# A change to a kernel

A Trainium2 kernel in raw Bass. Each change is traced through the code before it is run; then its result is given, and at the end why.

## The inputs

From the reference program:

~~~python
kernel_name = 'mk_prb_d1_jaxref_r4_24a59b'
_drawn_inputs = setup_inputs
def setup_inputs(seed: int=0):
    np.random.seed(seed)
    _w = jnp.asarray
    def _L0_attn_setup():
        import jax, jax.numpy as jnp
        import numpy as np
        H = 16
        key = jax.random.key(seed)
        ks = jax.random.split(key, 7)
        B, L, D, d = (1, 256, 256, 256 // H)
        s = 0.02
        return {'x': jax.random.normal(ks[0], (B, L, D), jnp.float32), 'Wq': jax.random.normal(ks[1], (D, D), jnp.float32) * s, 'Wk': jax.random.normal(ks[2], (D, D), jnp.float32) * s, 'Wv': jax.random.normal(ks[3], (D, D), jnp.float32) * s, 'Wo': jax.random.normal(ks[4], (D, D), jnp.float32) * s, 'gw': jax.random.normal(ks[5], (1, d), jnp.float32) * s, 'sw': jax.random.normal(ks[6], (1, d), jnp.float32) * s}
    _L0_attn_in = _L0_attn_setup()
    def _L0_ffn_setup():
        import jax, jax.numpy as jnp
        import numpy as np
        def _bitlinear(x, w_latent):
            scale = jax.lax.stop_gradient(jnp.clip(jnp.mean(jnp.abs(w_latent), axis=1, keepdims=True), 1e-05, None))
            tern = jnp.clip(jnp.round(w_latent / scale), -1.0, 1.0)
            w = w_latent + jax.lax.stop_gradient(tern - w_latent)
            return x @ (w * scale).T
        key = jax.random.key(seed)
        ks = jax.random.split(key, 6)
        dim, hidden, rank = (256, 1024, 16)
        B, S = (4, 1024)
        x = jax.random.normal(ks[0], (B, S, dim), dtype=jnp.float32)
        w_fc = 0.02 * jax.random.normal(ks[1], (hidden, dim), dtype=jnp.float32)
        w_proj = 0.02 * jax.random.normal(ks[2], (dim, hidden), dtype=jnp.float32)
        u = 0.02 * jax.random.normal(ks[3], (hidden, rank), dtype=jnp.float32)
        v = 0.02 * jax.random.normal(ks[4], (rank, dim), dtype=jnp.float32)
        fast_b = jax.random.normal(ks[5], (rank, rank), dtype=jnp.float32)
        gate = jnp.float32(0.05)
        return {'x': x, 'fast_b': fast_b, 'w_fc': w_fc, 'w_proj': w_proj, 'u': u, 'v': v, 'gate': gate}
    _L0_ffn_in = _L0_ffn_setup()
    _d = {'L0_attn_x': _L0_attn_in['x'], 'L0_attn_Wq': _L0_attn_in['Wq'], 'L0_attn_Wk': _L0_attn_in['Wk'], 'L0_attn_Wv': _L0_attn_in['Wv'], 'L0_attn_Wo': _L0_attn_in['Wo'], 'L0_attn_gw': _L0_attn_in['gw'], 'L0_attn_sw': _L0_attn_in['sw'], 'L0_ffn_fast_b': _L0_ffn_in['fast_b'], 'L0_ffn_w_fc': _L0_ffn_in['w_fc'], 'L0_ffn_w_proj': _L0_ffn_in['w_proj'], 'L0_ffn_u': _L0_ffn_in['u'], 'L0_ffn_v': _L0_ffn_in['v'], 'L0_ffn_gate': _L0_ffn_in['gate']}
    _x0 = _d['L0_attn_x']
    _d['L0_attn_x'] = jax.random.normal(jax.random.fold_in(jax.random.key(seed), 1), (8, 1024, 256), dtype=_x0.dtype)
    del _x0
    return _d
def setup_inputs(seed=0):
    import zlib
    import numpy as np
    out = dict(_drawn_inputs(seed))
    spreads = {}
    factors = {'L0_attn_Wq': 4.262,
     'L0_attn_Wk': 4.38,
     'L0_attn_Wv': 4.216,
     'L0_attn_Wo': 4.226,
     'L0_attn_gw': 8.0,
     'L0_attn_sw': 4.544,
     'L0_ffn_fast_b': 8.0,
     'L0_ffn_u': 8.0,
     'L0_ffn_v': 8.0,
     'L0_ffn_w_fc': 8.0}
    for name, (base, spread) in spreads.items():
        noise = np.random.default_rng([zlib.crc32(name.encode()), seed]).standard_normal(out[name].shape)
        drawn = base * np.exp(spread * noise) if base else spread * noise
        out[name] = jnp.asarray(drawn.astype(out[name].dtype))
    for name, factor in factors.items():
        out[name] = (out[name] * factor).astype(out[name].dtype)
    return out
~~~

## The kernel

This version passes the check below. Parts that the changes do not touch are left out, as marked.

~~~python
from contextlib import ExitStack
import numpy as np
import concourse.bass as bass
from concourse import mybir
F32 = mybir.dt.float32
F32R = mybir.dt.float32r
F16 = mybir.dt.float16
I32 = mybir.dt.int32
ALU = mybir.AluOpType
ACT = mybir.ActivationFunctionType
AX = mybir.AxisListType
P = 128
B, L, D = 8, 1024, 256
H, HD = 16, 16
HID = 1024
RANK = 16
KT = D // P
HT = HID // P
UNIT = 256
CH = UNIT // P
NU = L // UNIT
PAIRS = H // 2
LOGITS = D + RANK
# ... lines 24 to 32 stand in the diff
    return not isinstance(b, int) or 0 <= b < B
def upto(b, u, per_unit, k):
    return (b * NU + u) * per_unit + k + 1
def started(value):
    return not isinstance(value, int) or value > 0
def gated_attention_ternary_ffn(nc, x, w_qk, w_qkvz_t, wo_t, gates, low_rank, w_fc, w_proj, shapes, out):
    x_v = x.rearrange("b l d -> (b l) d").rearrange("(t c p) d -> t p c d", c=CH, p=P)
    out_v = out.rearrange("b l d -> (b l) d").rearrange("(t c p) d -> t p c d", c=CH, p=P)
    with ExitStack() as ctx:
        def sb(name, shape, dt=F32):
            return ctx.enter_context(nc.sbuf_tensor(name, shape, dt))
        def psum(name):
            return ctx.enter_context(nc.psum_tensor(name, [P, 512], F32))
        def sem(name):
            return ctx.enter_context(nc.semaphore(name))
        shapes_sb = sb("shapes_sb", [P, 3 * P + KT * H])
        ident_sb = shapes_sb[:, 0:P]
# ... lines 50 to 56 stand in the diff
        wtok_l = sb("wtok_l", [P, KT, WTOK], F32R)
        wo_stage = sb("wo_stage", [P, KT, D])
# ... lines 59 to 89 left out
        xn = sb("xn", [P, 2, CH, D])
        xt_h = sb("xt_h", [P, NU, CH, KT, P], F32R)
# ... lines 92 to 103 stand in the diff
        log_den = sb("log_den", [P, CH, H])
        before = sb("before", [P, 2, CH, H])
# ... lines 106 to 109 left out
        write = sb("write", [P, 2, CH, H])
        decay_out = sb("decay_out", [P, CH, H])
# ... lines 112 to 118 stand in the diff
        attn_h = sb("attn_h", [P, 2, CH, KT, P], F32R)
# ... lines 120 to 123 left out
        sq_l = sb("sq_l", [P, 4, 512], F32R)
# ... lines 125 to 133 stand in the diff
        rank_nat = y_both[:, 0:2].rearrange("p g c n -> p (g c n)").rearrange("p (t n) -> p t n", t=HT)
        front_a = psum("front_a")
        front_b = psum("front_b")
        score_bank = [psum("score_a"), psum("score_b")]
        attn_bank = psum("attn_bank")
# ... lines 139 to 142 left out
        z_l_done = sem("z_l_done")
        x_loaded = [sem(f"x_loaded{i}") for i in range(NU)]
        heads_loaded = sem("heads_loaded")
# ... lines 146 to 149 left out
        zeroed = sem("zeroed")
# ... lines 151 to 154 left out
        wtok_h_done = sem("wtok_h_done")
# ... lines 156 to 164 left out
        xn_done = sem("xn_done")
# ... lines 166 to 178 stand in the diff
        log_den_done = sem("log_den_done")
        before_step = sem("before_step")
        log_c_done = sem("log_c_done")
# ... lines 182 to 186 left out
        decay_t_done = sem("decay_t_done")
        v_pad_done = sem("v_pad_done")
        score_full = sem("score_full")
        mask_done = sem("mask_done")
        values_done = sem("values_done")
        attn_full = sem("attn_full")
# ... lines 193 to 210 left out
        PE_HEAD_SUM, PE_SMALL, PE_RANK = 1, 2, 3
# ... lines 212 to 217 stand in the diff
            flat = v_pad[:, par, c].rearrange("p h x -> p (h x)")[:, first * 2 * HD:(first + count) * 2 * HD]
            return flat.rearrange("p (g s e) -> p g s e", s=4, e=HD)[:, :, 0:4:3, :]
        block = ctx.enter_context(nc.Block())
        @block.sync
        def _(sp):
            def load(b, u):
                if not exists(b):
                    return
                if started(upto(b, u, 1, 0) - NU):
                    sp.wait_ge(y_out_done, upto(b, u, 1, 0) - NU)
                sp.dma_start(x_sb[:, u], x_v[b * NU + u]).then_inc(x_loaded[u], 16)
            def store(b, u):
                if not exists(b):
# ... lines 231 to 247 stand in the diff
                for u in range(NU):
# ... lines 249 to 252 left out
            for par in range(2):
                sp.wait_ge(stored[par], 16 * B * NU // 2)
        @block.gpsimd
        def _(pool):
# ... lines 257 to 278 left out
            def values_and_decay(b, u):
# ... lines 280 to 287 left out
                for c in range(CH):
                    if c == CH - 1:
                        pool.wait_ge(decay_out_done, upto(b, u, 1, 0))
                        if started(upto(b, u, FILLS, GCT) - FILLS):
                            pool.wait_ge(front_full, upto(b, u, FILLS, GCT) - FILLS)
                    val = vg[:, par, c, 0:D].rearrange("p (g s e) -> p g s e", s=2, e=HD)
                    fac = heads_bc(write[:, par, c], HD).rearrange("p (g s) e -> p g s e", s=2)
                    nc.gpsimd.tensor_tensor(v_heads(par, c, 0, H), val, fac, ALU.mult).then_inc(v_pad_done, 1)
# ... lines 296 to 298 left out
            def diagonal_state(b, u, c):
                if not exists(b):
                    return
# ... lines 302 to 308 stand in the diff
                    return
                pb, pu = unit_after(b, u, -2)
# ... lines 311 to 316 left out
                nc.gpsimd.tensor_tensor(attn_l[:, u % 2, c], attn[:, c], attn_h[:, u % 2, c].bitcast(F32),
                                        ALU.subtract).then_inc(attn_l_done, 1)
# ... lines 319 to 366 left out
        def _(act):
            def filled(b, u, fill):
                act.wait_ge(front_full, upto(b, u, FILLS, fill))
                return front_a if fill in FRONT_A else front_b
            def rstd_guess(b, u):
                if not exists(b):
                    return
                par = u % 2
                act.wait_ge(ln_ready, upto(b, u, 1, 0))
                nc.scalar.activation(log_var[:, par], var_eps[:, par], ACT.Ln).then_inc(log_var_done, 1)
                act.wait_ge(log_var_done, upto(b, u, 1, 0))
                nc.scalar.activation(guess[:, par], log_var[:, par], ACT.Exp, scale=-0.5).then_inc(guess_done, 1)
            def xt_high(b, u):
                if not exists(b):
                    return
                bank = filled(b, u, XT)
                pb, pu = unit_after(b, u, -NU)
                if exists(pb):
# ... lines 385 to 407 stand in the diff
                act.wait_ge(vg_done, upto(b, u, CH, CH - 1))
                pb, pu = unit_after(b, u, -1)
# ... lines 410 to 413 left out
            def gate_log(b, u):
# ... lines 415 to 417 left out
                pb, pu = unit_after(b, u, -1)
                if exists(pb):
# ... lines 420 to 456 stand in the diff
                act.wait_ge(log_c_done, upto(b, u, 1, 0))
# ... lines 458 to 461 left out
            def decay_transposed(b, u):
                if not exists(b):
                    return
                bank = filled(b, u, GCT)
# ... lines 466 to 470 left out
            def squares(b, u, q):
                if not exists(b):
                    return
                n = q % 2
                act.wait_ge(hid_full, upto(b, u, 4, q))
                nc.scalar.activation(relu[:, n], hid_bank[n][:], ACT.Relu).then_inc(relu_done, 1)
                if started(upto(b, u, 4, q) - 2):
                    act.wait_ge(sq_l_done, upto(b, u, 4, q) - 2)
                act.wait_ge(relu_done, upto(b, u, 4, q))
                for i in range(2):
                    half = slice(i * UNIT, (i + 1) * UNIT)
                    last = nc.scalar.activation(sq[:, n, half], relu[:, n, half], ACT.Square,
                                                scale=fc_scale[:, 0, 2 * q + i:2 * q + i + 1])
# ... lines 484 to 505 stand in the diff
                for t in range(tiles):
                    last = nc.scalar.activation(scratch[:, t], nat[:, t], ACT.Abs, accum_out=scales[:, 0, t:t + 1])
                last.then_inc(abs_sums_done, 1)
# ... lines 509 to 515 stand in the diff
                                     ACT.Copy).then_inc(ffn_taken, 1)
            def rank_high(i):
                act.wait_ge(ffn_fill, RANK_FILL[i] + 1)
                nc.scalar.activation(rank_w[:, 512 * i:512 * i + 512], score_bank[i][:],
                                     ACT.Copy).then_inc(ffn_taken, 1)
            def proj_taken(i):
                act.wait_ge(ffn_fill, PROJ_FILL[i] + 1)
                nc.scalar.activation(wproj_t[:, 2 * i:2 * i + 2, :],
                                     proj_banks[i][:].rearrange("p (t n) -> p t n", t=2),
                                     ACT.Copy).then_inc(ffn_taken, 1)
            def set_up():
# ... lines 527 to 531 left out
                act.wait_ge(abs_sums_done, 1)
# ... lines 533 to 553 stand in the diff
                fc_taken(2)
# ... lines 555 to 557 left out
            act.dma_start(qk_nat, w_qk.rearrange("w (t p) n -> p w t n", p=P)).then_inc(heads_loaded, 16)
            act.dma_start(gates_sb[:], gates.rearrange("g p t -> p g t")).then_inc(heads_loaded, 16)
            act.dma_start(fc_nat, w_fc.rearrange("(t p) n -> p t n", p=P)).then_inc(fc_loaded, 16)
            act.dma_start(pj_nat, w_proj.rearrange("(t p) n -> p t n", p=P)).then_inc(proj_loaded, 16)
# ... lines 562 to 572 left out
        def _(dve):
            steps = [0]
            def count(ins):
                steps[0] += 1
                ins.then_inc(setup_v, 1)
# ... lines 578 to 640 left out
            def set_up():
# ... lines 642 to 644 left out
                waits_for_stats(*first)
# ... lines 646 to 653 stand in the diff
# ... lines 654 to 661 left out
# ... lines 662 to 676 stand in the diff
# ... lines 677 to 735 left out
            def xt_low(b, u):
                if not exists(b):
                    return
# ... lines 739 to 756 stand in the diff
# ... lines 757 to 764 left out
            def sums_before(b, u):
                if not exists(b):
                    return
                par = u % 2
# ... lines 769 to 815 left out
            def mask(b, u, c, g):
# ... lines 817 to 825 stand in the diff
                if not exists(b):
                    return
                par = u % 2
                dve.wait_ge(attn_full, upto(b, u, CH, c))
# ... lines 830 to 865 left out
            def slot(b, u):
# ... lines 867 to 880 stand in the diff
# ... lines 881 to 907 left out
# ... lines 908 to 914 stand in the diff
# ... lines 915 to 952 left out
            def set_up():
# ... lines 954 to 974 stand in the diff
# ... lines 975 to 981 left out
            def tokens_t(b, u):
                if not exists(b):
# ... lines 984 to 1059 stand in the diff
                mm(cum, ones[:], before[:, u % 2].rearrange("p c h -> p (c h)"), start=False, stop=True)
                pe.wait_ge(z3_done, upto(b, u, 1, 0))
                for c in range(CH):
                    last = nc.tensor.transpose(front_a[:, CH * H + c * P:CH * H + c * P + P], z3[:, c], ident_sb)
                last.then_inc(front_full, 1)
# ... lines 1065 to 1071 stand in the diff
                        at = (c * KT + t) * P
                        last = nc.tensor.transpose(front_b[:, at:at + P], decay_rep[:, c, t * P:t * P + P], ident_sb)
                last.then_inc(front_full, 1)
            def scores(b, u, c, g):
# ... lines 1076 to 1088 stand in the diff
                    return
                par = u % 2
                pe.wait_ge(v_pad_done, upto(b, u, CH, c))
# ... lines 1092 to 1110 stand in the diff
                    return
                pe.wait_ge(q_t_done, upto(b, u, 1, 0))
# ... lines 1113 to 1119 stand in the diff
                if not exists(b):
                    return
                bank = hid_bank[q % 2]
                if started(upto(b, u, 4, q) - 2):
                    pe.wait_ge(relu_done, upto(b, u, 4, q) - 2)
                pe.wait_ge(z_l_done, upto(b, u, 1, 0))
                for i in range(2):
                    j = 2 * q + i
                    place = bank[:, i * UNIT:(i + 1) * UNIT]
                    for t in range(KT):
                        for part in (xt_h, xt_l):
                            mm(place, wfc_t[:, t, j * P:j * P + P], part[:, u, :, t],
                               start=(t == 0 and part is xt_h), stop=False)
                    last = mm(place, rank_w[:, j * P:j * P + P], z_stack[:, u], start=False, stop=True)
                last.then_inc(hid_full, 1)
            def projected(b, u, q):
                if not exists(b):
                    return
                if q == 0:
                    pb, pu = unit_after(b, u, -1)
                    if exists(pb):
                        pe.wait_ge(y_scaled_done, upto(pb, pu, 1, 0))
                pe.wait_ge(sq_l_done, upto(b, u, 4, q))
                for i in range(2):
                    for c in range(CH):
                        for n, part in enumerate((sq_h, sq_l)):
                            at = i * UNIT + c * P
                            last = mm(y_bank[:, c * D:(c + 1) * D], part[:, q, at:at + P], wproj_t[:, 2 * q + i],
                                      start=(q == i == c == n == 0), stop=False, skip_group_check=True)
                last.then_inc(proj_done, 1)
            def attn_projected(b, u):
                if not exists(b):
                    return
                par = u % 2
# ... lines 1154 to 1162 left out
            def slot(b, u):
# ... lines 1164 to 1197 stand in the diff
                tokens_t(*after)
# ... lines 1199 to 1246 left out
~~~

## The check

Each version is built for the chip and then run in the instruction-level simulator with its race detector on. The run must end, and the outputs must be finite and agree with the reference within bounds. A version can fail by a data race, a semaphore race, a deadlock, NaN or inf, wrong values, a read of memory that it has not written, or a refusal by the build. The simulator fills memory that was never written with NaN and refuses most reads of bytes that still belong to an earlier tile. The race detector takes semaphore waits and drains, with what follows from them, as order. Queue order serves between TensorE's matmuls and transposes, except in the row-tile case below; on another engine it does not order a compute instruction's write after an earlier compute instruction's read, whatever the distance. It also counts as data races, when nothing orders them, two engines on one PSUM bank and 32-partition quadrant, reads included; two matmuls from different row tiles of one tiling mode into one bank and quadrant; and two Pool instructions in which different Q7 cores both read or both write the same 16 partitions, the cores being counted from each operand's start partition. A wait on an engine's compute instruction covers its earlier compute instructions. Most reads of SBUF or PSUM bytes last written under another tensor's name are refused, padding included.

## Change 1, to the kernel above

~~~diff
--- before.py
+++ after.py
@@ -24,9 +24,11 @@
 VG = LOGITS + 2 * H
 WTOK = 2 * D + VG
 EPS = 1e-5
-(XT, QK0, VG0, QK1, VG1, KS0, QS0, CUM, QT, KS1, QS1, GCT) = range(12)
-FILLS = 12
-FRONT_A = (XT, VG0, VG1, CUM, QS0, QS1)
+(XT, QT, KP, VG0, KT_, VG1, CUM, GCT) = range(8)
+FILLS = 8
+FRONT_A = (XT, KP, KT_, CUM)
+PART = 4
+STACK_DMAS = 2 * PART
 def unit_after(b, u, k):
     return b + (u + k) // NU, (u + k) % NU
 def exists(b):
@@ -50,7 +52,7 @@
         causal_sb = shapes_sb[:, P:2 * P]
         same_head_sb = shapes_sb[:, 2 * P:3 * P]
         head_of_sb = shapes_sb[:, 3 * P:].rearrange("p (t h) -> p t h", t=KT)
-        ident16 = sb("ident16", [P, P], F16)
+        state_mask = sb("state_mask", [P, P])
         ones = sb("ones", [P, P])
         w_stage = sb("w_stage", [P, KT, WTOK])
         wtok_h = sb("wtok_h", [P, KT, WTOK], F32R)
@@ -92,12 +94,13 @@
         z3 = sb("z3", [P, CH, P])
         z_stack = sb("z_stack", [P, NU, CH * P], F32R)
         xt_l = sb("xt_l", [P, NU, CH, KT, P], F32R)
-        qk = sb("qk", [P, 2, CH, 2 * D])
+        k_tok = sb("k_tok", [P, 2, CH, D])
         vg = sb("vg", [P, 2, CH, VG])
-        parts = sb("parts", [P, CH, 2 * H, 4, HD], F16)
-        k_stack = sb("k_stack", [P, 2, CH, PAIRS, P], F16)
-        q_diag = sb("q_diag", [P, 2, CH, PAIRS, 2, P], F16)
-        q_t = sb("q_t", [P, 2, CH, KT, P])
+        q16 = sb("q16", [P, 2, KT, UNIT], F16)
+        k16 = sb("k16", [P, 2, KT, UNIT], F16)
+        k_stack = sb("k_stack", [P, 2, PAIRS, UNIT], F16)
+        q_diag = sb("q_diag", [P, 2, PAIRS, 2, UNIT], F16)
+        q_t = sb("q_t", [P, 2, KT, UNIT])
         exp_neg = sb("exp_neg", [P, CH, 2 * H])
         gate_den = sb("gate_den", [P, CH, H])
         write_den = sb("write_den", [P, CH, H])
@@ -112,7 +115,7 @@
         decay_rep = sb("decay_rep", [P, CH, D])
         decay_t = sb("decay_t", [P, 2, CH, KT, P])
         v_pad = sb("v_pad", [P, 2, CH, H, 2 * HD])
-        masked = sb("masked", [P, 4, 512])
+        masked = sb("masked", [P, CH, 4, 512])
         state = sb("state", [P, KT, P])
         state_diag = sb("state_diag", [P, KT, P])
         attn = sb("attn", [P, CH, KT, P])
@@ -125,9 +128,9 @@
         y_both = sb("y_both", [P, 4, CH, D])
         y_scaled, y_out = y_both[:, 0:2], y_both[:, 2:4]
         fc_nat = relu_sq[:].rearrange("p g n -> p (g n)").rearrange("p (t n) -> p t n", t=HT)
-        pj_nat = masked[:].rearrange("p g n -> p (g n)").rearrange("p (t n) -> p t n", t=KT)
+        pj_nat = masked[:, 1].rearrange("p g n -> p (g n)").rearrange("p (t n) -> p t n", t=KT)
         qk_nat = y_both[:, 0:2]
-        fc_below = k_stack[:, 1].rearrange("p c g n -> p (c g n)").rearrange("p (t n) -> p t n", t=HT)
+        fc_below = k_stack[:, 1].rearrange("p g n -> p (g n)").rearrange("p (t n) -> p t n", t=HT)
         spare = y_both[:, 2:4].rearrange("p g c n -> p (g c n)").bitcast(F16)
         fc_abs = spare.rearrange("p (t n) -> p t n", t=HT)
         pj_below = spare.rearrange("p (t n) -> p t n", t=KT)
@@ -166,13 +169,14 @@
         front_full = sem("front_full")
         xt_h_done = sem("xt_h_done")
         xt_l_done = sem("xt_l_done")
-        qk_done = sem("qk_done")
         vg_done = sem("vg_done")
-        part_h_done = sem("part_h_done")
-        part_l_done = sem("part_l_done")
-        parts_done = sem("parts_done")
-        k_stack_done = sem("k_stack_done")
-        q_diag_done = sem("q_diag_done")
+        k_tok_done = sem("k_tok_done")
+        q16_h_done = sem("q16_h_done")
+        q16_l_done = sem("q16_l_done")
+        k16_h_done = sem("k16_h_done")
+        k16_l_done = sem("k16_l_done")
+        q_stacked = [sem("q_stacked_even"), sem("q_stacked_odd")]
+        k_stacked = [sem("k_stacked_even"), sem("k_stacked_odd")]
         q_t_done = sem("q_t_done")
         exp_neg_done = sem("exp_neg_done")
         dens_done = sem("dens_done")
@@ -212,6 +216,11 @@
         fc_banks = [hid_bank[0], hid_bank[1], y_bank, attn_bank]
         proj_banks = [hid_bank[0], hid_bank[1], attn_bank, y_bank]
         FC_FILL, RANK_FILL, PROJ_FILL, SCALE_ROW_FILL, FFN_FILLS = (0, 3, 4, 5), (1, 2), (6, 7, 8, 9), 10, 11
+        def stacked_upto(b, u):
+            return (b * (NU // 2) + u // 2 + 1) * 16 * STACK_DMAS
+        def by_lane(ap, t):
+            cols = ap[:, t, 0:2 * D].rearrange("p (w g s e) -> p w g s e", g=4, s=2, e=HD)
+            return cols.rearrange("p w g s e -> p w s e g")
         def heads_bc(ap, n):
             return ap.unsqueeze(len(ap.shape)).to_broadcast([*ap.shape, n])
         def v_heads(par, c, first, count):
@@ -231,17 +240,53 @@
                     return
                 sp.wait_ge(y_out_done, upto(b, u, 1, 0))
                 sp.dma_start(out_v[b * NU + u], y_out[:, u % 2]).then_inc(stored[u % 2], 16)
+            def stack_queries(b, u):
+                if not exists(b):
+                    return
+                par = u % 2
+                sp.wait_ge(q16_l_done, upto(b, u, 1, 0))
+                pb, pu = unit_after(b, u, -2)
+                if exists(pb):
+                    sp.wait_ge(score_full, upto(pb, pu, 4 * CH, 4 * CH - 1))
+                if isinstance(b, int) and b == 0 and u < 2:
+                    sp.wait_ge(zeroed, 5)
+                for s in range(2):
+                    for n, part in enumerate((0, 1, 0, 1)):
+                        rows = slice(64 * s + HD * n, 64 * s + HD * (n + 1))
+                        sp.dma_start(q_diag[rows, par, :, s, :],
+                                     q16[64 * s:64 * s + 64, part]).then_inc(q_stacked[par], 16)
+            def stack_keys(b, u):
+                if not exists(b):
+                    return
+                par = u % 2
+                sp.wait_ge(k16_l_done, upto(b, u, 1, 0))
+                pb, pu = unit_after(b, u, -2)
+                if exists(pb):
+                    sp.wait_ge(score_full, upto(pb, pu, 4 * CH, 4 * CH - 1))
+                for s in range(2):
+                    for n, part in enumerate((0, 0, 1, 1)):
+                        rows = slice(64 * s + HD * n, 64 * s + HD * (n + 1))
+                        sp.dma_start(k_stack[rows, par],
+                                     k16[64 * s:64 * s + 64, part]).then_inc(k_stacked[par], 16)
             def slot(b, u):
+                nxt = unit_after(b, u, 1)
+                stack_queries(*nxt)
+                stack_keys(*nxt)
                 load(*unit_after(b, u, 3))
                 store(*unit_after(b, u, -1))
             load(0, 0)
             sp.dma_start(shapes_sb[:], shapes).then_inc(heads_loaded, 16)
+            for s in range(2):
+                lanes = shapes[:, 2 * P:3 * P].rearrange("(g s e) n -> s e g n", g=4, s=2)[s]
+                sp.dma_start(state_mask[64 * s:64 * s + 64, :], lanes).then_inc(heads_loaded, 16)
             sp.dma_start(w_stage[:, :, 0:2 * D + LOGITS],
                          w_qkvz_t.rearrange("(t p) n -> p t n", p=P)).then_inc(tokens_w_loaded, 16)
             sp.dma_start(low_rank_sb[:], low_rank).then_inc(tokens_w_loaded, 16)
             sp.dma_start(wo_stage[:], wo_t.rearrange("(t p) n -> p t n", p=P)).then_inc(wo_loaded, 16)
             load(0, 1)
             load(0, 2)
+            stack_queries(0, 0)
+            stack_keys(0, 0)
             for u in range(NU):
                 slot(0, u)
             with sp.Fori(1, B - 1) as b:
@@ -302,7 +347,7 @@
                 pool.wait_ge(state_done, upto(b, u, CH, c))
                 if (u, c) != (NU - 1, CH - 1):
                     nc.gpsimd.tensor_tensor(state_diag[:], state[:],
-                                            same_head_sb.unsqueeze(1).to_broadcast([P, KT, P]),
+                                            state_mask[:].unsqueeze(1).to_broadcast([P, KT, P]),
                                             ALU.mult).then_inc(state_diag_done, 1)
             def attn_parts(b, u, c):
                 if not exists(b):
@@ -385,23 +430,46 @@
                     act.wait_ge(hid_full, upto(pb, pu, 4, 3))
                 nc.scalar.activation(xt_h[:, u], bank[:].rearrange("p (c t n) -> p c t n", c=CH, t=KT),
                                      ACT.Copy).then_inc(xt_h_done, 1)
-            def projected(b, u, c):
-                if not exists(b):
-                    return
-                par = u % 2
-                bank = filled(b, u, [QK0, QK1][c])
+            def query_t(b, u):
+                if not exists(b):
+                    return
+                bank = filled(b, u, QT)
+                pb, pu = unit_after(b, u, -1)
+                if exists(pb):
+                    act.wait_ge(q_stacked[1 - u % 2], stacked_upto(pb, pu))
+                nc.scalar.activation(q16[:, 0], bank[:].rearrange("p (t n) -> p t n", t=KT),
+                                     ACT.Copy).then_inc(q16_h_done, 1)
                 pb, pu = unit_after(b, u, -2)
                 if exists(pb):
                     act.wait_ge(attn_full, upto(pb, pu, CH, CH - 1))
+                nc.scalar.activation(q_t[:, u % 2], bank[:].rearrange("p (t n) -> p t n", t=KT),
+                                     ACT.Copy).then_inc(q_t_done, 1)
+            def keys(b, u):
+                if not exists(b):
+                    return
+                bank = filled(b, u, KP)
+                pb, pu = unit_after(b, u, -2)
+                if exists(pb):
+                    act.wait_ge(attn_full, upto(pb, pu, CH, CH - 1))
+                nc.scalar.activation(k_tok[:, u % 2], bank[:].rearrange("p (c n) -> p c n", c=CH),
+                                     ACT.Copy).then_inc(k_tok_done, 1)
+            def keys_high(b, u):
+                if not exists(b):
+                    return
+                bank = filled(b, u, KT_)
+                pb, pu = unit_after(b, u, -1)
+                if exists(pb):
+                    act.wait_ge(k_stacked[1 - u % 2], stacked_upto(pb, pu))
+                nc.scalar.activation(k16[:, 0], bank[:].rearrange("p (t n) -> p t n", t=KT),
+                                     ACT.Copy).then_inc(k16_h_done, 1)
+            def values_gates(b, u, c):
+                if not exists(b):
+                    return
+                bank = filled(b, u, [VG0, VG1][c])
+                pb, pu = unit_after(b, u, -2)
+                if exists(pb):
                     act.wait_ge(v_pad_done, upto(pb, pu, CH, CH - 1))
-                nc.scalar.activation(qk[:, par, c], bank[:], ACT.Copy).then_inc(qk_done, 1)
-                pb, pu = unit_after(b, u, -1)
-                if exists(pb):
-                    act.wait_ge(front_full, upto(pb, pu, FILLS, QS1))
-                nc.scalar.activation(parts[:, c, :, 0, :], bank[:].rearrange("p (h e) -> p h e", e=HD),
-                                     ACT.Copy).then_inc(part_h_done, 1)
-                bank = filled(b, u, [VG0, VG1][c])
-                nc.scalar.activation(vg[:, par, c], bank[:, 0:VG], ACT.Copy).then_inc(vg_done, 1)
+                nc.scalar.activation(vg[:, u % 2, c], bank[:, 0:VG], ACT.Copy).then_inc(vg_done, 1)
             def gate_exp(b, u):
                 if not exists(b):
                     return
@@ -420,37 +488,11 @@
                     act.wait_ge(front_full, upto(pb, pu, FILLS, CUM))
                     act.wait_ge(before_step, upto(pb, pu, 2, 1))
                 nc.scalar.activation(log_den[:], gate_den[:], ACT.Ln).then_inc(log_den_done, 1)
-            def keys_stacked(b, u, c):
-                if not exists(b):
-                    return
-                bank = filled(b, u, [KS0, KS1][c])
-                pb, pu = unit_after(b, u, -2)
-                if exists(pb):
-                    act.wait_ge(score_full, upto(pb, pu, 4 * CH, 4 * CH - 1))
-                nc.scalar.activation(k_stack[:, u % 2, c], bank[:].bitcast(F16).rearrange("p (g n) -> p g n", g=PAIRS),
-                                     ACT.Copy).then_inc(k_stack_done, 1)
-            def queries_stacked(b, u, c):
-                if not exists(b):
-                    return
-                bank = filled(b, u, [QS0, QS1][c])
-                if isinstance(b, int) and b == 0 and u < 2:
-                    act.wait_ge(zeroed, 5)
-                for half in range(2):
-                    rows = slice(64 * half, 64 * half + 64)
-                    nc.scalar.activation(q_diag[rows, u % 2, c, :, half, :],
-                                         bank[rows].bitcast(F16).rearrange("p (g n) -> p g n", g=PAIRS),
-                                         ACT.Copy).then_inc(q_diag_done, 1)
             def z_high(b, u):
                 if not exists(b):
                     return
                 bank = filled(b, u, CUM)
                 nc.scalar.activation(z_stack[:, u], bank[:, CH * H:CH * H + CH * P], ACT.Copy).then_inc(z_h_done, 1)
-            def query_t(b, u):
-                if not exists(b):
-                    return
-                bank = filled(b, u, QT)
-                nc.scalar.activation(q_t[:, u % 2], bank[:].rearrange("p (c t n) -> p c t n", c=CH, t=KT),
-                                     ACT.Copy).then_inc(q_t_done, 1)
             def decay_exp(b, u):
                 if not exists(b):
                     return
@@ -484,22 +526,20 @@
                 last.then_inc(sq_done, 1)
             def slot(b, u):
                 nxt, prev, after = unit_after(b, u, 1), unit_after(b, u, -1), unit_after(b, u, 2)
-                projected(*nxt, 0)
+                query_t(*nxt)
+                keys(*nxt)
                 squares(*prev, 0)
-                projected(*nxt, 1)
+                values_gates(*nxt, 0)
+                squares(*prev, 1)
+                keys_high(*nxt)
+                values_gates(*nxt, 1)
                 gate_exp(*nxt)
-                keys_stacked(*nxt, 0)
                 gate_log(*nxt)
-                queries_stacked(*nxt, 0)
-                squares(*prev, 1)
                 squares(*prev, 2)
                 rstd_guess(*after)
+                z_high(*nxt)
                 decay_exp(*nxt)
-                z_high(*nxt)
-                query_t(*nxt)
                 squares(*prev, 3)
-                keys_stacked(*nxt, 1)
-                queries_stacked(*nxt, 1)
                 decay_transposed(*nxt)
                 xt_high(*after)
             def abs_sums(nat, tiles, scales, scratch):
@@ -509,7 +549,10 @@
             def token_weights_high():
                 for t in range(KT):
                     act.wait_ge(setup_v, V_W_STAGE - KT + 1 + t)
-                    nc.scalar.activation(wtok_h[:, t], w_stage[:, t], ACT.Copy).then_inc(wtok_h_done, 1)
+                    nc.scalar.activation(wtok_h[:, t, 0:2 * D].rearrange("p (w s e g) -> p w s e g", s=2, e=HD, g=4),
+                                         by_lane(w_stage, t), ACT.Copy)
+                    nc.scalar.activation(wtok_h[:, t, 2 * D:], w_stage[:, t, 2 * D:],
+                                         ACT.Copy).then_inc(wtok_h_done, 1)
             def fc_taken(i):
                 act.wait_ge(ffn_fill, FC_FILL[i] + 1)
                 nc.scalar.activation(wfc_t[:, i // 2, 512 * (i % 2):512 * (i % 2) + 512], fc_banks[i][:],
@@ -533,21 +576,19 @@
                 abs_sums(pj_nat, KT, pj_scale, pj_below)
                 xt_high(*first)
                 token_weights_high()
-                projected(*first, 0)
-                projected(*first, 1)
+                query_t(*first)
+                keys(*first)
+                values_gates(*first, 0)
+                keys_high(*first)
+                values_gates(*first, 1)
                 gate_exp(*first)
-                keys_stacked(*first, 0)
                 gate_log(*first)
-                queries_stacked(*first, 0)
                 fc_taken(0)
                 rstd_guess(*second)
+                z_high(*first)
                 decay_exp(*first)
-                z_high(*first)
-                query_t(*first)
                 rank_high(0)
                 rank_high(1)
-                keys_stacked(*first, 1)
-                queries_stacked(*first, 1)
                 fc_taken(1)
                 decay_transposed(*first)
                 xt_high(*second)
@@ -646,8 +687,7 @@
                 moments_of(*first)
                 scalars_of(*first)
                 refine_rstd(*first)
-                dve.wait_ge(heads_loaded, 16 * 3)
-                nc.vector.tensor_copy(ident16[:], ident_sb)
+                dve.wait_ge(heads_loaded, 16 * 5)
                 head_scales()
                 dve.wait_ge(abs_sums_done, 1)
                 scales_of(fc_scale, D)
@@ -662,15 +702,20 @@
                 xt_low(*first)
                 for t in range(KT):
                     dve.wait_ge(wtok_h_done, t + 1)
-                    count(nc.vector.tensor_tensor(wtok_l[:, t], w_stage[:, t], wtok_h[:, t].bitcast(F32), ALU.subtract))
+                    lanes = "p (w s e g) -> p w s e g"
+                    nc.vector.tensor_tensor(wtok_l[:, t, 0:2 * D].rearrange(lanes, s=2, e=HD, g=4), by_lane(w_stage, t),
+                                            wtok_h[:, t, 0:2 * D].bitcast(F32).rearrange(lanes, s=2, e=HD, g=4),
+                                            ALU.subtract)
+                    count(nc.vector.tensor_tensor(wtok_l[:, t, 2 * D:], w_stage[:, t, 2 * D:],
+                                                  wtok_h[:, t, 2 * D:].bitcast(F32), ALU.subtract))
                 assert steps[0] == V_WTOK
                 rank_weights()
-                qk_parts(*first, 0)
+                queries_low(*first)
+                keys_low(*first)
                 dve.wait_ge(below_done, 1)
                 ternary(fc_nat, HT, fc_scale, fc_below)
                 assert steps[0] == V_FC_TERNARY
                 dens(*first)
-                qk_parts(*first, 1)
                 sums_before(*first)
                 stats_of(*second)
                 waits_for_stats(*second)
@@ -739,18 +784,18 @@
                 dve.wait_ge(xt_h_done, upto(b, u, 1, 0))
                 nc.vector.tensor_tensor(xt_l[:, u], front_a[:].rearrange("p (c t n) -> p c t n", c=CH, t=KT),
                                         xt_h[:, u].bitcast(F32), ALU.subtract).then_inc(xt_l_done, 1)
-            def qk_parts(b, u, c):
-                if not exists(b):
-                    return
-                src = qk[:, u % 2, c].rearrange("p (h e) -> p h e", e=HD)
-                dve.wait_ge(part_h_done, upto(b, u, CH, c))
-                nc.vector.tensor_tensor(parts[:, c, :, 2, :], src, parts[:, c, :, 0, :],
-                                        ALU.subtract).then_inc(part_l_done, 1)
-                dve.wait_ge(part_l_done, upto(b, u, CH, c))
-                q, k = parts[:, c, 0:H], parts[:, c, H:2 * H]
-                nc.vector.tensor_copy(q[:, :, 1::2, :], q[:, :, 0::2, :])
-                nc.vector.tensor_copy(k[:, :, 3, :], k[:, :, 0, :])
-                nc.vector.tensor_copy(k[:, :, 1, :], k[:, :, 2, :]).then_inc(parts_done, 1)
+            def queries_low(b, u):
+                if not exists(b):
+                    return
+                dve.wait_ge(q16_h_done, upto(b, u, 1, 0))
+                nc.vector.tensor_tensor(q16[:, 1], front_b[:].rearrange("p (t n) -> p t n", t=KT), q16[:, 0],
+                                        ALU.subtract).then_inc(q16_l_done, 1)
+            def keys_low(b, u):
+                if not exists(b):
+                    return
+                dve.wait_ge(k16_h_done, upto(b, u, 1, 0))
+                nc.vector.tensor_tensor(k16[:, 1], front_a[:].rearrange("p (t n) -> p t n", t=KT), k16[:, 0],
+                                        ALU.subtract).then_inc(k16_l_done, 1)
             def dens(b, u):
                 if not exists(b):
                     return
@@ -817,9 +862,9 @@
                 if not exists(b):
                     return
                 dve.wait_ge(score_full, upto(b, u, 4 * CH, 4 * c + g))
-                if started(upto(b, u, 2 * CH, 2 * c + g // 2) - 2):
-                    dve.wait_ge(values_done, upto(b, u, 2 * CH, 2 * c + g // 2) - 2)
-                nc.vector.tensor_tensor(masked[:, g].rearrange("p (h n) -> p h n", h=4),
+                if started(upto(b, u, CH, c) - CH):
+                    dve.wait_ge(values_done, upto(b, u, CH, c) - CH)
+                nc.vector.tensor_tensor(masked[:, c, g].rearrange("p (h n) -> p h n", h=4),
                                         score_bank[g % 2][:].rearrange("p (h n) -> p h n", h=4),
                                         causal_sb.unsqueeze(1).to_broadcast([P, 4, P]), ALU.mult).then_inc(mask_done, 1)
             def chunk_out(b, u, c):
@@ -867,14 +912,14 @@
                 nxt, prev, after = unit_after(b, u, 1), unit_after(b, u, -1), unit_after(b, u, 2)
                 mask(b, u, 0, 0)
                 mask(b, u, 0, 1)
+                queries_low(*nxt)
                 mask(b, u, 0, 2)
                 mask(b, u, 0, 3)
-                qk_parts(*nxt, 0)
                 stats_of(*after)
                 split_squares(*prev, 0)
-                qk_parts(*nxt, 1)
+                keys_low(*nxt)
+                chunk_out(b, u, 0)
                 dens(*nxt)
-                chunk_out(b, u, 0)
                 waits_for_stats(*after)
                 mask(b, u, 1, 0)
                 moments_of(*after)
@@ -908,7 +953,7 @@
         def _(pe):
             mm = nc.tensor.matmul
             def head_products():
-                pe.wait_ge(heads_loaded, 16 * 3)
+                pe.wait_ge(heads_loaded, 16 * 5)
                 pe.wait_ge(setup_v, V_ROW_MAX)
                 mm(score_bank[0][:, 0:2 * KT], same_head_sb, row_max[:].rearrange("p w t -> p (w t)"),
                    start=True, stop=True).then_inc(setup_pe, 1)
@@ -954,21 +999,19 @@
                 first, second = (0, 0), (0, 1)
                 head_products()
                 pe.wait_ge(setup_v, V_WTOK)
-                project(*first, 0)
-                project(*first, 1)
-                stack_keys(*first, 0)
-                stack_queries(*first, 0)
+                queries_t(*first)
+                keys(*first)
+                values_gates(*first, 0)
+                keys_t(*first)
+                values_gates(*first, 1)
                 pe.wait_ge(setup_v, V_FC_TERNARY)
                 fc_weights(0)
                 rank_weights(0)
                 rank_weights(1)
                 fc_weights(1)
                 cumulate(*first)
-                queries_t(*first)
                 fc_weights(2)
                 fc_weights(3)
-                stack_keys(*first, 1)
-                stack_queries(*first, 1)
                 decay_rows(*first)
                 tokens_t(*second)
                 pe.wait_ge(setup_v, V_PJ_TERNARY)
@@ -984,76 +1027,66 @@
                     return
                 pb, pu = unit_after(b, u, -1)
                 if exists(pb):
-                    pe.wait_ge(q_diag_done, upto(pb, pu, 2 * CH, 3))
+                    pe.wait_ge(log_c_done, upto(pb, pu, 1, 0))
+                    pe.wait_ge(z_l_done, upto(pb, pu, 1, 0))
                 for c in range(CH):
                     pe.wait_ge(xn_done, upto(b, u, CH, c))
                     for t in range(KT):
                         at = (c * KT + t) * P
                         last = nc.tensor.transpose(front_a[:, at:at + P], xn[:, u % 2, c, t * P:t * P + P], ident_sb)
                 last.then_inc(front_full, 1)
-            def token_product(bank, u, c, cols, width):
+            def token_product(place, u, c, cols, width, first, final):
                 n = 0
                 for t in range(KT):
                     for lhs, rhs in ((xt_h, wtok_h), (xt_h, wtok_l), (xt_l, wtok_h)):
-                        last = mm(bank[:, 0:width], lhs[:, u, c, t], rhs[:, t, cols:cols + width],
-                                  start=(n == 0), stop=(n == 3 * KT - 1))
+                        last = mm(place, lhs[:, u, c, t], rhs[:, t, cols:cols + width],
+                                  start=(first and n == 0), stop=(final and n == 3 * KT - 1), skip_group_check=True)
                         n += 1
                 return last
-            def project(b, u, c):
+            def queries_t(b, u):
                 if not exists(b):
                     return
                 pe.wait_ge(xt_l_done, upto(b, u, 1, 0))
+                pb, pu = unit_after(b, u, -1)
+                if exists(pb):
+                    pe.wait_ge(decay_t_done, upto(pb, pu, 1, 0))
+                for o in range(KT):
+                    n = 0
+                    for t in range(KT):
+                        for w, xs in ((wtok_h, xt_h), (wtok_l, xt_h), (wtok_h, xt_l)):
+                            last = mm(front_b[:, o * UNIT:(o + 1) * UNIT], w[:, t, o * P:o * P + P], xs[:, u, :, t],
+                                      start=(o == n == 0), stop=(n == 3 * KT - 1), skip_group_check=True)
+                            n += 1
+                last.then_inc(front_full, 1)
+            def keys(b, u):
+                if not exists(b):
+                    return
+                pe.wait_ge(xt_l_done, upto(b, u, 1, 0))
+                for c in range(CH):
+                    last = token_product(front_a[:, c * D:(c + 1) * D], u, c, D, D, c == 0, True)
+                last.then_inc(front_full, 1)
+            def values_gates(b, u, c):
+                if not exists(b):
+                    return
                 if c == 0:
-                    pb, pu = unit_after(b, u, -1)
-                    if exists(pb):
-                        pe.wait_ge(decay_t_done, upto(pb, pu, 1, 0))
+                    pe.wait_ge(q16_l_done, upto(b, u, 1, 0))
+                    pe.wait_ge(q_t_done, upto(b, u, 1, 0))
                 else:
-                    pe.wait_ge(part_h_done, upto(b, u, CH, 0))
-                token_product(front_b, u, c, 0, 2 * D).then_inc(front_full, 1)
-                if c == 1:
                     pe.wait_ge(vg_done, upto(b, u, CH, 0))
-                token_product(front_a, u, c, 2 * D, VG).then_inc(front_full, 1)
-            def stack_keys(b, u, c):
-                if not exists(b):
-                    return
-                bank = front_b[:].bitcast(F16)
-                pe.wait_ge(parts_done, upto(b, u, CH, c))
-                if c == 0:
-                    pe.wait_ge(part_h_done, upto(b, u, CH, 1))
-                else:
-                    pe.wait_ge(q_t_done, upto(b, u, 1, 0))
-                for g in range(PAIRS):
-                    last = nc.tensor.transpose(bank[:, g * P:g * P + P],
-                                               parts[:, c, H + 2 * g:H + 2 * g + 2].rearrange("p h s e -> p (h s e)"),
-                                               ident16[:])
-                last.then_inc(front_full, 1)
-            def stack_queries(b, u, c):
-                if not exists(b):
-                    return
-                bank = front_a[:].bitcast(F16)
-                if c == 0:
-                    pe.wait_ge(vg_done, upto(b, u, CH, 1))
-                else:
-                    pe.wait_ge(log_c_done, upto(b, u, 1, 0))
-                    pe.wait_ge(z_l_done, upto(b, u, 1, 0))
-                for g in range(PAIRS):
-                    last = nc.tensor.transpose(bank[:, g * P:g * P + P],
-                                               parts[:, c, 2 * g:2 * g + 2].rearrange("p h s e -> p (h s e)"),
-                                               ident16[:])
-                last.then_inc(front_full, 1)
-            def queries_t(b, u):
-                if not exists(b):
-                    return
-                pe.wait_ge(k_stack_done, upto(b, u, CH, 0))
-                for c in range(CH):
-                    for t in range(KT):
-                        at = (c * KT + t) * P
-                        last = nc.tensor.transpose(front_b[:, at:at + P], qk[:, u % 2, c, t * P:t * P + P], ident_sb)
+                token_product(front_b[:, 0:VG], u, c, 2 * D, VG, True, True).then_inc(front_full, 1)
+            def keys_t(b, u):
+                if not exists(b):
+                    return
+                pe.wait_ge(k_tok_done, upto(b, u, 1, 0))
+                for t in range(KT):
+                    for c in range(CH):
+                        at = t * UNIT + c * P
+                        last = nc.tensor.transpose(front_a[:, at:at + P], k_tok[:, u % 2, c, t * P:t * P + P], ident_sb)
                 last.then_inc(front_full, 1)
             def cumulate(b, u):
                 if not exists(b):
                     return
-                pe.wait_ge(q_diag_done, upto(b, u, 2 * CH, 1))
+                pe.wait_ge(k16_l_done, upto(b, u, 1, 0))
                 pe.wait_ge(before_step, upto(b, u, 2, 0))
                 cum = front_a[:, 0:CH * H]
                 mm(cum, causal_sb, log_den[:].rearrange("p c h -> p (c h)"), start=True, stop=False)
@@ -1065,7 +1098,7 @@
             def decay_rows(b, u):
                 if not exists(b):
                     return
-                pe.wait_ge(k_stack_done, upto(b, u, CH, 1))
+                pe.wait_ge(vg_done, upto(b, u, CH, 1))
                 pe.wait_ge(decay_rep_done, upto(b, u, 1, 0))
                 for c in range(CH):
                     for t in range(KT):
@@ -1076,13 +1109,15 @@
                 if not exists(b):
                     return
                 par = u % 2
-                pe.wait_ge(k_stack_done, upto(b, u, CH, c))
-                pe.wait_ge(q_diag_done, upto(b, u, 2 * CH, 2 * c + 1))
+                if (c, g) == (0, 0):
+                    pe.wait_ge(q_stacked[par], stacked_upto(b, u))
+                    pe.wait_ge(k_stacked[par], stacked_upto(b, u))
                 if started(upto(b, u, 4 * CH, 4 * c + g) - 2):
                     pe.wait_ge(mask_done, upto(b, u, 4 * CH, 4 * c + g) - 2)
                 for i in range(2):
-                    last = mm(score_bank[g % 2][:, i * 2 * P:(i + 1) * 2 * P], k_stack[:, par, c, 2 * g + i],
-                              q_diag[:, par, c, 2 * g + i].rearrange("p s n -> p (s n)"), start=True, stop=True)
+                    last = mm(score_bank[g % 2][:, i * 2 * P:(i + 1) * 2 * P],
+                              k_stack[:, par, 2 * g + i, c * P:(c + 1) * P],
+                              q_diag[:, par, 2 * g + i, :, c * P:(c + 1) * P], start=True, stop=True)
                 last.then_inc(score_full, 1)
             def state_update(b, u, c):
                 if not exists(b):
@@ -1092,19 +1127,22 @@
                 if started(upto(b, u, CH, c) - 1):
                     pe.wait_ge(attn_done, upto(b, u, CH, c) - 1)
                 for t in range(KT):
-                    mm(attn_bank[:, (2 + t) * P:(3 + t) * P], qk[:, par, c, D + t * P:D + t * P + P],
+                    mm(attn_bank[:, (2 + t) * P:(3 + t) * P], k_tok[:, par, c, t * P:t * P + P],
                        v_heads(par, c, t * H // KT, H // KT), start=(t == 0), stop=False, skip_group_check=True)
-            def values(b, u, c, half):
+            def values(b, u, c):
                 if not exists(b):
                     return
                 par = u % 2
-                pe.wait_ge(mask_done, upto(b, u, 4 * CH, 4 * c + 2 * half + 1))
-                for odd in range(2):
-                    for q in range(4):
-                        h = 2 * q + odd
-                        last = mm(attn_bank[32 * q:32 * q + 32, half * P:half * P + P], v_pad[:, par, c, 8 * half + h],
-                                  masked[:, 2 * half + h // 4, (h % 4) * P:(h % 4 + 1) * P],
-                                  start=False, stop=False, skip_group_check=True)
+                pe.wait_ge(mask_done, upto(b, u, 4 * CH, 4 * c + 3))
+                for half in range(KT):
+                    for odd in range(2):
+                        for q in range(4):
+                            pair = KT * q + half
+                            at = (pair % 2 * 2 + odd) * P
+                            last = mm(attn_bank[32 * q:32 * q + 32, half * P:half * P + P],
+                                      v_pad[:, par, c, 8 * half + 2 * q + odd],
+                                      masked[:, c, pair // 2, at:at + P],
+                                      start=False, stop=False, skip_group_check=True)
                 last.then_inc(values_done, 1)
             def carried(b, u, c):
                 if not exists(b):
@@ -1113,7 +1151,7 @@
                 if started(upto(b, u, CH, c) - 1):
                     pe.wait_ge(state_diag_done, upto(b, u, CH, c) - 1)
                 for t in range(KT):
-                    last = mm(attn_bank[:, t * P:t * P + P], state_diag[:, t], q_t[:, u % 2, c, t],
+                    last = mm(attn_bank[:, t * P:t * P + P], state_diag[:, t], q_t[:, u % 2, t, c * P:(c + 1) * P],
                               start=False, stop=True, skip_group_check=True)
                 last.then_inc(attn_full, 1)
             def hidden(b, u, q):
@@ -1164,34 +1202,30 @@
                 nxt, prev, after = unit_after(b, u, 1), unit_after(b, u, -1), unit_after(b, u, 2)
                 scores(b, u, 0, 0)
                 scores(b, u, 0, 1)
-                project(*nxt, 0)
+                queries_t(*nxt)
                 scores(b, u, 0, 2)
+                keys(*nxt)
                 scores(b, u, 0, 3)
                 hidden(*prev, 0)
+                values_gates(*nxt, 0)
+                keys_t(*nxt)
                 state_update(b, u, 0)
-                values(b, u, 0, 0)
-                project(*nxt, 1)
-                values(b, u, 0, 1)
+                values(b, u, 0)
+                hidden(*prev, 1)
                 carried(b, u, 0)
-                stack_keys(*nxt, 0)
-                stack_queries(*nxt, 0)
-                hidden(*prev, 1)
+                values_gates(*nxt, 1)
                 scores(b, u, 1, 0)
                 scores(b, u, 1, 1)
                 projected(*prev, 0)
                 hidden(*prev, 2)
                 scores(b, u, 1, 2)
                 scores(b, u, 1, 3)
+                projected(*prev, 1)
+                cumulate(*nxt)
+                hidden(*prev, 3)
                 state_update(b, u, 1)
-                cumulate(*nxt)
-                queries_t(*nxt)
-                values(b, u, 1, 0)
-                hidden(*prev, 3)
-                projected(*prev, 1)
-                stack_keys(*nxt, 1)
-                values(b, u, 1, 1)
+                values(b, u, 1)
                 carried(b, u, 1)
-                stack_queries(*nxt, 1)
                 projected(*prev, 2)
                 decay_rows(*nxt)
                 projected(*prev, 3)
~~~

### Trace

1. Hunks in order.
- Fills: eight per unit; `FRONT_A = (XT, KP, KT_, CUM)`, the rest on front_b; `STACK_DMAS` = 8.
- `state_mask` replaces `ident16`.
- New SBUF tensors `k_tok`, `q16`, `k16`; `k_stack`, `q_diag`, `q_t` reshaped; `parts`, `qk` removed.
- `masked` gains a CH axis; `pj_nat` is `masked[:, 1]`; `fc_below` stays `k_stack[:, 1]`.
- New semaphores `k_tok_done`, `q16_*`, `k16_*`, `q_stacked[2]`, `k_stacked[2]`.
- Helpers `stacked_upto`, `by_lane`.
- SP: `stack_queries`, `stack_keys` (SBUF to SBUF DMAs); two `state_mask` loads on `heads_loaded`.
- Pool: `diagonal_state` reads `state_mask`.
- ACT: `query_t`, `keys`, `keys_high`, `values_gates`; new slot and set-up order; permuted `wtok_h`.
- DVE: `heads_loaded` wait 80; permuted `wtok_l`; `queries_low`, `keys_low`; `mask` waits on `values_done` counted per chunk.
- PE: new fills; `scores` waits on the stacked semaphores; `values` handles a whole chunk; new slot order.

2. Fill numbering. PE issues queries_t, keys, values_gates 0, keys_t, values_gates 1, cumulate, decay_rows, tokens_t of the next unit, in both set-up and slot. That is QT, KP, VG0, KT_, VG1, CUM, GCT, XT, matching `range(8)`. `heads_loaded`: SP shapes + 2 masks, ACT `qk_nat` + gates = 5 DMAs = 80, as waited.

3. front_a, fill against previous readers. KP after XT waits `xt_l_done`, which follows `xt_h_done`. KT_ waits `k_tok_done`. CUM waits `k16_l_done`, which follows `k16_h_done`. XT waits `log_c_done` and `z_l_done` of the previous unit. Each printed refill is covered.

4. front_b. QT waits `decay_t_done` of the previous unit; VG0 waits `q16_l_done` and `q_t_done`; VG1 waits `vg_done` chunk 0; GCT waits `vg_done` chunk 1. The refills are ordered. The QT fill, though, now has three readers.

5. Readers of QT, unit (0,0). ACT `query_t`:
`activation(q16[:, 0], bank[:]..., ACT.Copy).then_inc(q16_h_done, 1)`, then
`activation(q_t[:, u % 2], bank[:]..., ACT.Copy).then_inc(q_t_done, 1)`; `bank` is front_b, all 128 partitions, all 512 columns.
DVE `queries_low`:
`dve.wait_ge(q16_h_done, upto(b, u, 1, 0))`, then `tensor_tensor(q16[:, 1], front_b[:]..., q16[:, 0], subtract)`.
Is the DVE read ordered with the second ACT read? `q16_h_done` reaches 1 when the first copy completes. That covers ACT's earlier instructions, not the later `q_t` copy. ACT has no wait on `q16_l_done` between the copies; its only wait there is `attn_full` of unit u−2, absent for (0,0) and (0,1), and earlier than this unit's DVE work in any case. On DVE, the earlier waits in set-up (`wtok_h_done`, `xt_h_done`) name ACT instructions issued before `query_t`. `rank_weights()` on DVE is left out; a wait there cannot reach a later ACT instruction through PE either, since PE `rank_weights` comes after `values_gates(first, 0)`, which needs `q16_l_done`, and such a wait would deadlock. In the slot, `queries_low(*nxt)` follows `mask(b,u,0,1)`, whose `score_full` wait names PE work issued before `queries_t(*nxt)`. So in every unit ScalarE and VectorE read front_b, same bank and all four quadrants, with nothing between them. The Trainium skill, PSUM — Partial Sum Buffer, states that two engines on one bank and quadrant collide, a ScalarE read against a VectorE read included, and the check counts it. This is a data race.

6. The key path for comparison. `keys_high` reads front_a once and increments `k16_h_done`; `keys_low` waits for it. ACT's next front_a read is `z_high`, behind the CUM fill, which waits `k16_l_done`. Sequential, no collision.

7. q16/k16 reuse. ACT rewrites `q16[:, 0]` after `q_stacked[1 - u % 2]` reaches `stacked_upto` of the previous unit: (0,0) gives 128, (0,2) gives 256, (7,3) gives (14+1+1)·128 = 2048, eight DMAs of 16 per unit per parity. DVE's write of `q16[:, 1]` follows through `q16_h_done`. The same holds for k16. Can a wait at 128 be met by a mix of units? Unit (0,2) DMAs on parity 0 wait `score_full` of (0,0), which follows PE's wait at 128; ACT's wait at 128 precedes `q16_h_done` of (0,1), and so precedes (0,2)'s. Increments of later units come after both waits.

8. Stack DMAs. Source `q16[64s:64s+64, part]` is 64 × 2 × 256 elements; destination `q_diag[16 rows, par, :, s, :]` is 16 × 8 × 256; both 32768, fp16 to fp16, no cast, partitions from dim 0. Source partition 4e+g, tile t maps to row e, pair 2g+t, consistent with `by_lane` order (s, e, g). Whether the builder takes DMAs whose two sides differ in shape: the Trainium skill does not say. Overwrites wait `score_full` of unit u−2.

9. Aliases. `stack_keys(0,1)` writes `k_stack[:, 1]`, which is `fc_below`. It waits `k16_l_done` = 2, from `keys_low(0,1)` in DVE's first slot, after `ternary(fc_nat, ...)` on the same engine; that wait covers the earlier reads. `pj_nat` = `masked[:, 1]` is first overwritten by `mask(0,0,1,0)`, which waits `score_full` 5; PE reads of it in set-up precede those scores; the exact lines are left out.

10. `masked` and score banks. `mask` chunk c waits `values_done` at upto − 2, the previous unit's same chunk, one increment per chunk. `scores` keeps its `mask_done` − 2 wait. PE `values(b,u,0)` needs masks 0..3, and DVE issues them after `queries_low`, which needs QT, issued on PE after scores (0,1). `scores(0,3)` waits mask 1, already issued. No cycle. SP `stack_queries(0,1)` waits on DVE slot work that needs only x units already loaded; `load(0,3)` comes later and is needed later.

11. Accumulation. `queries_t` and `keys` use `start` on the first matmul only; the second group writes disjoint columns whose bits are clear, so it overwrites first. Operands: `wtok_h[...]` and `by_lane` have four free dims (2,2,16,4); the skill describes a 4-D tensor layout, and whether ScalarE takes all four is not stated. `state_mask` is read by Pool after `state_done`, which follows DVE's wait at 80. Values indexing: half 0, q 1, odd 0 gives pair 2, `masked[:, c, 1, 0:128]`, head 2·1+0 of tile 0 with g = 1, s = 0, matching.

12. Weighing. The front_b read pair of step 5 is unordered on every schedule and appears already in unit (0,0). A build refusal of the reshaping DMA or the four-dim patterns is possible but not shown by any printed rule. The forecast is a data race, the PSUM bank conflict between the `q_t` copy on ScalarE and `queries_low` on VectorE.

Verdict before the run: it fails with a data race (chance of passing: 5 in 100).

### Result

The version failed with a data race.

~~~text
PsumBankConflict: PSUM bank conflict (core 0): DVE READ(front_b) and the earlier Activation READ(front_b) both use PSUM bank 1, partitions 0-31, and nothing orders them: the earlier instruction is Activation instruction #23 and engine DVE is only synchronized with Activation instructions through #22.
Prior Instruction I-962 : ACT Activation out=[dt.float32@q_t_set:[[1024, 128], [1, 512]]] in=[dt.float32@front_b_set:[[512, 128], [1, 512]], 0, 1, 0] func=ActivationFunctionType.Copy  update:S[q_t_done]++1
Current Instruction I-1975 : DVE TensorTensor wait:S[q16_h_done]>=1 out=[dt.float16@q16_set+512:[[1024, 128], [1, 512]]] in=[dt.float32@front_b_set:[[512, 128], [1, 512]], dt.float16@q16_set:[[1024, 128], [1, 512]]] op=AluOpType.subtract  update:S[q16_l_done]++1
~~~

## Trying a fix

Step 5 found it: Activation #23 is I-962, the `q_t` copy, and `q16_h_done`>=1 orders I-1975 only behind #22. DVE must await `q_t_done`. Likely the same slip: moving `z_high` ahead of `decay_exp`, which waits `log_c_done`, likely exposes DVE's `front_a` read; restore that order.

~~~diff
--- before.py
+++ after.py
@@ -538,6 +538,6 @@
                 squares(*prev, 2)
                 rstd_guess(*after)
+                decay_exp(*nxt)
                 z_high(*nxt)
-                decay_exp(*nxt)
                 squares(*prev, 3)
                 decay_transposed(*nxt)
@@ -586,6 +586,6 @@
                 fc_taken(0)
                 rstd_guess(*second)
+                decay_exp(*first)
                 z_high(*first)
-                decay_exp(*first)
                 rank_high(0)
                 rank_high(1)
@@ -789,4 +789,5 @@
                     return
                 dve.wait_ge(q16_h_done, upto(b, u, 1, 0))
+                dve.wait_ge(q_t_done, upto(b, u, 1, 0))
                 nc.vector.tensor_tensor(q16[:, 1], front_b[:].rearrange("p (t n) -> p t n", t=KT), q16[:, 0],
                                         ALU.subtract).then_inc(q16_l_done, 1)
~~~

Waiting for `q_t_done` puts the `queries_low` read after both Activation reads. The `q_t` copy needs only `attn_full` of two units earlier, so no cycle follows. `decay_exp` before `z_high` is the order of the passing version in slot and set-up, and its `log_c_done` wait separates the CUM readers. Unprinted lines, later hazards from the new SP stacking and numerical layout remain risks, but a pass is more likely than not. Chance of passing: 72 in 100.

The patched version passed the check.

The pass confirms that the new wait orders the two QT readers. It cures the fault and gives up the overlap of `queries_low` with the `q_t` copy. PE's `q_t_done` wait is now redundant. The swap, a guess at left-out lines, was not tested alone. "needs only `attn_full`" is false: the copy also sits behind `front_full` and `q_stacked`, without a cycle. The patched version was not run on a chip.

## Why change 1 failed

The rule comes from the check and the Trainium skill, "PSUM — Partial Sum Buffer": two engines must not use one bank and quadrant at once, reads included.

In the kernel before the change, the `q_t` copy was the only printed reader of QT, and `qk_parts` read SBUF `qk`, not PSUM.

A chip can be harmed too (not run): by that page, such reads, where they overlap in time, raise `PSUM_COLLISION` with status 1004 and mostly return wrong data.

The trace in hindsight. Step 5 decided it. Step 10 is false in "DVE issues them after `queries_low`": masks 0 and 1 come before it, only 2 and 3 after. Step 11 is false in "(2,2,16,4)": `by_lane` takes `2 * D` = 512 columns, so w is 4 and the free dims are (4,2,16,4). Step 2 is loose in giving `tokens_t` to the next unit: the slot calls `tokens_t(*after)`, one unit further on, which the fill order needs. Steps 5 (DVE `rank_weights`) and 9 (`pj_nat` readers) rested on left-out lines; the message confirms step 5. The doubts of steps 8 and 11 are settled for the build of these operands alone: the patched version passed with the reshaping DMAs and the patterns written with four free dims. The trace never set the readers of CUM against each other, although the change moves `z_high` ahead of `decay_exp` and its `log_c_done` wait. That is likely a second conflict, on `front_a`; no run showed it, and the deciding lines are left out. The patched version puts `decay_exp` back ahead of `z_high`.

To carry over. When a change makes VectorE read a PSUM bank that ScalarE also reads, list every ScalarE read of that fill and check that each one that shares a quadrant with the VectorE read is ordered before it or after it. A wait for the ScalarE read whose output VectorE consumes orders only that read and the earlier ones.
